# A change to a kernel

A Trainium2 kernel in raw Bass. Each change is traced through the code before it is run; then its result is given, and at the end why.

## The inputs

From the reference program:

~~~python
kernel_name = 'mk_macaron_d1_jaxref_r8_966d9e'
~~~

The reference program's inputs, by name, type and shape:

~~~text
L0_attn_hidden_states: float32 [16, 256, 128]
L0_attn_Wq: float32 [128, 128]
L0_attn_Wk: float32 [128, 128]
L0_attn_Wv: float32 [128, 128]
L0_attn_Wb: float32 [128, 4]
L0_attn_conv_q_w: float32 [128, 4]
L0_attn_conv_k_w: float32 [128, 4]
L0_attn_conv_v_w: float32 [128, 4]
L0_attn_ms_w3: float32 [128, 3]
L0_attn_ms_w15: float32 [128, 15]
L0_attn_ms_w31: float32 [128, 31]
L0_attn_kernel_mix_w: float32 [96, 32]
L0_attn_channel_mixer_w: float32 [128, 128]
L0_attn_fusion_w1: float32 [140, 256]
L0_attn_fusion_b1: float32 [256]
L0_attn_fusion_w2: float32 [256, 12]
L0_attn_fusion_b2: float32 [12]
L0_attn_o_norm_w: float32 [32]
L0_attn_Wo: float32 [128, 128]
L0_ffn_gate_w: float32 [8, 128]
L0_ffn_wi_gate: float32 [8, 512, 128]
L0_ffn_wi_up: float32 [8, 512, 128]
L0_ffn_wo: float32 [8, 128, 512]
~~~

## The kernel

This version passes the check below. Parts that the changes do not touch are left out, as marked.

~~~python
from contextlib import ExitStack
import numpy as np
import concourse.bass as bass
from concourse import mybir
F32 = mybir.dt.float32
F32R = mybir.dt.float32r
BF16 = mybir.dt.bfloat16
U32 = mybir.dt.uint32
ALU = mybir.AluOpType
ACT = mybir.ActivationFunctionType
AX = mybir.AxisListType
P = 128
BATCH, SEQ, D = 16, 256, 128
H, DH = 4, 32
CHUNK = 32
NT = BATCH * SEQ // P
# ... lines 17 to 19 left out
NCH = SEQ // CHUNK
QC = P // CHUNK
E, TOPK, F = 8, 2, 512
CAP = int(BATCH * SEQ / E * 1.25)
SLOTS = E * CAP
CT = CAP // P
HALF = CAP // 2
FT = F // P
# ... lines 28 to 31 left out
FAR = (LAGS - NEAR) // 2
GRP = 8
YB = NT
SEQS = GRP * P // SEQ
HALVES = 2
HCH = NCH // HALVES
NH = NCH * H
XW = SEQ + TAPS
VW = SEQ + LAGS + 1
ZW = SEQ + 2
NGRP = NT // GRP
NOUT = 3 * H
# ... lines 44 to 61 left out
def bc(ap, shape):
    return ap.to_broadcast(list(shape))
# ... lines 64 to 70 left out
    def sem(self, name):
        return self.ctx.enter_context(self.nc.semaphore(name))
# ... lines 73 to 83 left out
        self.part = m.sb("part", [P, NEAR + 3, D])
# ... lines 85 to 152 left out
    def __init__(self, eng, sem, base=0):
        self.eng, self.sem, self.base, self.n = eng, sem, base, 0
# ... lines 155 to 158 left out
def wait_apart(eng, sem, value, beat):
    eng.wait_ge(sem, value)
    eng.sem_inc(beat, 1)
def layernorm_stats(dve, link, stat, mv, tiles, varied, beat):
    for j, tile in enumerate(tiles):
        last = dve.bn_stats(stat[:, j, :], tile)
# ... lines 165 to 167 left out
        last = dve.bn_aggr(mv[:, j, :], stat[:, j, :])
    last.then_inc(varied, 1)
def scatter(pool, k, io, j, c, sent):
    pool.indirect_dma_start(io.queue[c], bass.IndirectOffsetOnAxis(ap=k.slot[:, j, c:c + 1], axis=0),
                            k.xn[:, j, :], None, bounds_check=SLOTS - 1, oob_is_err=False).then_inc(sent, 16)
def gather(pool, io, c, slot, dst, got):
    pool.indirect_dma_start(dst, None, io.rows[c], bass.IndirectOffsetOnAxis(ap=slot, axis=0)).then_inc(got, 16)
def route(nc, io, keep, name, raw=None):
# ... lines 176 to 178 left out
        sem = lambda s: m.sem(f"{name}_{s}")
        sb = lambda s, shape, dt=F32: m.sb(f"{name}_{s}", shape, dt)
        stat, mv = sb("stat", [P, GRP, 6]), sb("mv", [P, GRP, 2])
        std, rstd = sb("std", [P, GRP]), sb("rstd", [P, GRP])
# ... lines 183 to 185 left out
        top, index = sb("top", [P, GRP, 8]), sb("index", [P, GRP, 8], U32)
# ... lines 187 to 195 left out
        chain, beat = sem("chain"), sem("beat")
        varied, rooted, normed, turned = sem("varied"), sem("rooted"), sem("normed"), sem("turned")
        evac, scored, gapped, powered = sem("evac"), sem("scored"), sem("gapped"), sem("powered")
        counted, placed, slotted, sent = sem("counted"), sem("placed"), sem("slotted"), sem("sent")
        later = sem("later")
# ... lines 201 to 237 left out
            def statistics(g):
                if raw and g < 2:
                    dve.wait_ge(xgot[g], 16)
                layernorm_stats(dve, link, stat, mv, [k.x[:, g * GRP + j, :] for j in range(GRP)], varied, beat)
            def normalise(g):
                dve.wait_ge(rooted, g + 1)
                link(dve.reciprocal(rstd[:], std[:]))
                for j in range(GRP):
                    last = dve.tensor_scalar(xn[:, g * GRP + j, :], k.x[:, g * GRP + j, :],
                                             mv[:, j, 0:1], rstd[:, j:j + 1], ALU.subtract, ALU.mult)
                last.then_inc(normed, 1)
# ... lines 249 to 345 left out
def load_expert(sp, io, w, e, got):
    sp.dma_start(w[:].rearrange("p a b -> p (a b)"), io.wexp[bass.ds(e * P, P), :]).then_inc(got, 16)
def experts(nc, io, keep, name, raw=None):
    k = keep
    with ExitStack() as ctx:
        m = Memory(nc, ctx)
        sem = lambda s: m.sem(f"{name}_{s}")
        sb = lambda s, shape, dt=F32: m.sb(f"{name}_{s}", shape, dt)
        w = [k.w, sb("expert1", [P, 3, F])]
        xs = [sb(f"xs{i}", [P, CT, D]) for i in range(2)]
        xhi, xlo = ([sb(f"x{n}{i}", [P, CAP], F32R) for i in range(2)] for n in ("hi", "lo"))
        whi, wlo = ([sb(f"w{n}{i}", [P, 2, F], F32R) for i in range(2)] for n in ("hi", "lo"))
        sg = [sb(f"sg{i}", [P, HALF]) for i in range(2)]
        hid = [sb(f"hid{i}", [P, FT, CAP]) for i in range(2)]
        rows = [sb(f"rows{i}", [P, CT, D]) for i in range(2)]
# ... lines 361 to 372 stand in the diff
        stored = [[sem(f"stored{c}{i}") for i in range(2)] for c in range(TOPK)]
        sent, fetched = sem("sent"), sem("fetched")
# ... lines 375 to 545 stand in the diff
                    raw.fold_taps(pool, k, folded, stacked)
                if raw and i == 5:
# ... lines 548 to 550 left out
            pool.wait_ge(sent, 16 * NT)
# ... lines 552 to 558 stand in the diff
                    raw.split_lags(pool, k, folded)
            pool.wait_ge(fetched, 16 * NT)
def behind(eng, sem, value):
    if value > 0:
        eng.wait_ge(sem, value)
# ... lines 564 to 566 left out
        part = prod[:, 0:shape[1] * shape[2]].rearrange("p (i c) -> p i c", i=shape[1])
# ... lines 568 to 571 left out
def attention(nc, io, keep):
# ... lines 573 to 578 left out
    with ExitStack() as ctx:
        m = Memory(nc, ctx)
        sem = lambda s: m.sem("a_" + s)
        sb = lambda s, shape, dt=F32: m.sb("a_" + s, shape, dt)
        second = k.w[:].rearrange("p a b -> p (a b)")[:, 0:GRP * D].rearrange("p (j d) -> p j d", d=D)
        stat, mv = sb("stat", [P, GRP, 6]), sb("mv", [P, GRP, 2])
        std, rstd = sb("std", [P, GRP]), sb("rstd", [P, GRP])
        xhi, xlo = ([sb(f"x{n}{i}", [P, SEQS, XW], F32R) for i in range(2)] for n in ("hi", "lo"))
        kq = sb("kq", [P, 3, NCH, SEQS, CHUNK])
        v32 = sb("v32", [P, NCH, SEQS, CHUNK])
# ... lines 589 to 591 left out
        vh = sb("vh", [P, NCH, SEQS, DH])
# ... lines 593 to 595 left out
        ksum, beta, bvk = sb("ksum", [P, NH]), sb("beta", [P, NH]), sb("bvk", [P, 3, NH])
        low, nmat, inv = sb("low", [P, CHUNK, NH]), sb("nmat", [P, CHUNK, CHUNK]), sb("inv", [P, CHUNK, CHUNK])
        prod = sb("prod", [P, CHUNK * CHUNK // 4])
        solve_u = low[:].rearrange("p a b -> p (a b)").rearrange("p (g i) -> p g i", i=CHUNK)
        solve_w = nmat
        loc = [sb(f"loc{i}", [P, NH, CHUNK]) for i in range(2)]
        u, wT = sb("u", [P, NCH, SEQS, DH]), sb("wT", [P, NCH, SEQS, CHUNK])
        state = sb("state", [P, SEQS * DH])
# ... lines 604 to 614 left out
        rmv = sb("rmv", [P, GRP, 2])
# ... lines 616 to 618 left out
        best, index = sb("best", [P, GRP, 8]), sb("index", [P, GRP, 8], U32)
# ... lines 620 to 628 left out
        po = m.ps("a_po", [P, 2, 512])
        pc = m.ps("a_pc", [P, 512])
        pread, pstate = pc[:, 0:P], pc[:, P:2 * P]
# ... lines 632 to 634 left out
        gathered, combined, varied, rooted, normed = (sem(n) for n in ("gathered", "combined", "varied", "rooted",
                                                                       "normed"))
        turned, xhigh, xlow = sem("turned"), sem("xhigh"), sem("xlow")
        projected, bprojected, silued, tanhed, squared, sumsq, measured = (
            sem(n) for n in ("projected", "bprojected", "silued", "tanhed", "squared", "sumsq", "measured"))
# ... lines 640 to 646 stand in the diff
        zdone, zkept, chaned, mskept = sem("zdone"), sem("zkept"), sem("chaned"), sem("mskept")
        meaned, meanturned, meankept, meanlow, hidden, gelued = (
            sem(n) for n in ("meaned", "meanturned", "meankept", "meanlow", "hidden", "gelued"))
# ... lines 650 to 652 left out
        rvaried, rrooted, rnormed, rturned, revac, scored, read_scores = (
            sem(n) for n in ("rvaried", "rrooted", "rnormed", "rturned", "revac", "scored", "read_scores"))
        gapped, rpowered, counted, placed, posread, slotted, sent = (
            sem(n) for n in ("gapped", "rpowered", "counted", "placed", "posread", "slotted", "sent"))
        wgot = sem("wgot")
# ... lines 658 to 691 left out
        def _(pe):
            ident = k.const[:, C_ID:C_ID + P]
            def turn(a):
                pe.wait_ge(normed, a + 1)
                for b in range(2):
                    behind(pe, zkept, 4 * (a - 1) + 1 + b if a else 0)
                    for j in range(4):
                        mm = pe.transpose(pz[:, b, j * P:j * P + P], k.xn[:, a * GRP + b * 4 + j, :], ident)
                    mm.then_inc(turned, 1)
# ... lines 701 to 771 left out
            def turn_values(g, half):
                if half:
                    pe.wait_ge(vkept, 2 * g + 1)
                else:
                    behind(pe, posread, g)
                for i in range(HCH):
                    mm = pe.transpose(pp[:, 0, i * P:i * P + P], chunks(v32[:], half * HCH + i), ident)
                mm.then_inc(vturned, 1)
# ... lines 780 to 794 left out
            def solve_values(g, half):
                if half:
                    pe.wait_ge(ukept, 2 * g + 1)
                else:
                    pe.wait_ge(prepared, g + 1)
                    pe.wait_ge(vready, g + 1)
                    pe.wait_ge(masked, QUARTERS * g + QUARTERS)
                    behind(pe, oscaled, 2 * g)
                for i in range(HCH):
                    n = half * HCH + i
                    for s in range(SEQS):
                        at = (i * SEQS + s) * DH
                        for h in range(H):
                            mm = pe.matmul(pp[strip(h), 2, at:at + DH], solve_u[strip(h), n * SEQS + s, :],
                                           vh[strip(h), n, s, :], start=True, stop=True)
                mm.then_inc(usolved, 1)
            def solve_keys(g, half):
# ... lines 812 to 817 stand in the diff
                    for s in range(SEQS):
                        at = (i * SEQS + s) * CHUNK
                        for h in range(H):
                            mm = pe.matmul(po[strip(h), 1, at:at + CHUNK], kn[g % 2][strip(h), n, s, :],
                                           solve_w[strip(h), n * SEQS + s, :], start=True, stop=True)
                mm.then_inc(wsolved, 1)
            def read(g, n):
                if n == 0:
                    return
                pe.wait_ge(stated, 7 * g + n)
# ... lines 828 to 965 left out
            def stage(g):
# ... lines 967 to 977 left out
                def slot(f):
# ... lines 979 to 983 left out
                    if here and f == 3:
# ... lines 985 to 999 stand in the diff
                    if here and f == 15:
                        channels(2 * g + 1)
                    large(f, 1)
                for n in range(NCH):
# ... lines 1004 to 1009 left out
                assert not ahead or (at["keys"], at["values"]) == (KEYS, VALUES)
                assert not here or at["scales"] == SCALES
                part = 0
# ... lines 1013 to 1035 stand in the diff
                    output(2 * g)
# ... lines 1037 to 1054 stand in the diff
            pe.wait_ge(padded, 1)
            turn(0)
            for g in range(-1, NGRP):
# ... lines 1058 to 1064 left out
        def _(dve):
# ... lines 1066 to 1080 left out
            def statistics(a, mv, varied):
                for j in range(GRP):
                    last = dve.bn_stats(stat[:, j, :], tile(a, j))
                link(last)
                for j in range(GRP):
                    last = dve.bn_aggr(mv[:, j, :], stat[:, j, :])
                last.then_inc(varied, 1)
            def normalise(a, mv, std, rstd, rooted, normed):
                dve.wait_ge(rooted, a + 1)
                link(dve.reciprocal(rstd[:], std[:]))
                for j in range(GRP):
                    last = dve.tensor_scalar(k.xn[:, a * GRP + j, :], tile(a, j), mv[:, j, 0:1], rstd[:, j:j + 1],
                                             ALU.subtract, ALU.mult)
                last.then_inc(normed, 1)
            def low_rows(a, b):
                dve.wait_ge(xhigh, 2 * a + b + 1)
                part = lambda ap: ap[:, 2 * b:2 * b + 2, PAD:PAD + SEQ]
                dve.tensor_tensor(part(xlo[a % 2]), pz[:, b, :].rearrange("p (s l) -> p s l", s=2), part(xhi[a % 2]),
                                  ALU.subtract).then_inc(xlow, 1)
            def low_values(a, b):
                dve.wait_ge(vhigh, 2 * a + b + 1)
                part = lambda ap: ap[:, 2 * b:2 * b + 2, LAGS - 1:LAGS - 1 + SEQ].rearrange("p s (n c) -> p s n c", n=NCH)
                dve.tensor_tensor(part(vlo), v32[:, :, 2 * b:2 * b + 2, :].rearrange("p n s c -> p s n c"),
                                  part(vhi), ALU.subtract).then_inc(vlow, 1)
            flat = lambda ap: ap.rearrange("p n s c -> p (n s c)")
            both = lambda ap: ap.rearrange("p a b -> p (a b)")
            def cross_keys(a):
                dve.wait_ge(silued, UNITS * a + 2)
# ... lines 1109 to 1115 stand in the diff
                                  ALU.add).then_inc(ksummed, 1)
            def betas(a):
                dve.wait_ge(tanhed, 2 * a + 2)
                behind(dve, wsolved, 2 * a)
                link(dve.transpose(both(nmat[:]), both(low[:])))
                dve.tensor_scalar(beta[:], both(nmat[:])[:, 0:NH * CHUNK:CHUNK], 0.5, 0.5, ALU.mult, ALU.add)
            def weights(a):
                dve.wait_ge(krooted, a + 1)
                link(dve.reciprocal(ksum[:], ksum[:]))
                link(dve.tensor_tensor(bvk[:, 0, :], beta[:], ksum[:], ALU.mult))
                dve.scalar_tensor_tensor(bvk[:, 2, :], bvk[:, 0, :], -1.0, ksum[:], ALU.mult, ALU.mult)
                link(dve.tensor_tensor(bvk[:, 1, :], bvk[:, 0, :], ksum[:], ALU.mult))
            def mask(a, j):
# ... lines 1129 to 1133 left out
                dve.tensor_tensor(loc[a % 2][:, own, :], part(a % 2),
                                  bc(k.const[:, C_INC:C_INC + CHUNK].unsqueeze(1), lanes), ALU.mult).then_inc(masked, 1)
            def factors(a):
                dve.wait_ge(masked, QUARTERS * a + QUARTERS)
                dve.wait_ge(identified, a + 1)
                link(dve.transpose(both(nmat[:]), both(low[:])))
            def invert(a, first, last):
                substitute(dve, link, nmat, inv, prod, first, last)
            def query_lengths(a):
# ... lines 1143 to 1168 stand in the diff
            def scale_out(q):
                g, half = divmod(q, 2)
                dve.wait_ge(returned, q + 1)
                dve.tensor_tensor(delta[half][:].rearrange("p n (h d) -> p n h d", h=H),
                                  oback[half].rearrange("p (n h d) -> p n h d", n=HCH, h=H),
                                  bc(rn[g % 2][:, half * HCH:half * HCH + HCH, :].unsqueeze(3), [P, HCH, H, DH]),
                                  ALU.mult).then_inc(oscaled, 1)
            def means(q):
# ... lines 1177 to 1228 left out
            def add_output(q):
                g, half = divmod(q, 2)
                dve.wait_ge(done, q + 1)
                x = k.x[:, g * GRP:(g + 1) * GRP, :].rearrange("p (s f) d -> p s f d", f=HALVES)[:, :, half, :]
                dve.tensor_tensor(x, x, pp[:, 0, :].rearrange("p (s d) -> p s d", s=SEQS), ALU.add).then_inc(added, 1)
# ... lines 1234 to 1254 left out
            def assign(r):
                own = slice(r * GRP, (r + 1) * GRP)
                dve.wait_ge(placed, r + 1)
                dve.tensor_tensor(hits[:], pp[:, 0, 0:GRP * TOPK * E].rearrange("p (a b) -> p a b", b=E),
                                  hot[:].rearrange("p a b c -> p (a b) c"), ALU.mult).then_inc(posread, 1)
# ... lines 1260 to 1264 left out
                dve.tensor_scalar(k.slot[:, own, :], place[:], float(SLOTS), None, ALU.add).then_inc(slotted, 1)
                dve.wait_ge(rpowered, r + 1)
                link(dve.tensor_scalar(gap[:], ratio[:], 1.0, None, ALU.add))
# ... lines 1268 to 1327 stand in the diff
                    low_values(a, 1)
                if here:
# ... lines 1330 to 1377 stand in the diff
            for part in (vhi, vlo):
                dve.memset(part[:, :, 0:LAGS - 1].bitcast(F32), 0.0)
# ... lines 1380 to 1383 left out
            dve.sem_inc(padded, 1)
# ... lines 1385 to 1400 left out
        def _(act):
            def root_rows(a):
                act.wait_ge(varied, a + 1)
                act.activation(std[:], mv[:, :, 1], ACT.Sqrt, bias=k.eps[:, 0:1]).then_inc(rooted, 1)
# ... lines 1405 to 1485 left out
            def power(q):
                act.wait_ge(lowered, q + 1)
                act.activation(lg[q % 2][:], lg[q % 2][:], ACT.Exp).then_inc(powered, 1)
            def square(q):
                act.wait_ge(mixed, q + 1)
                act.activation(direct[:], delta[q % 2][:], ACT.Square).then_inc(sqd, 1)
            def root_mix(q):
                act.wait_ge(summed, q + 1)
                act.activation(ors[:], oss[:], ACT.Sqrt, bias=k.eps[:, 2:3], scale=1.0 / DH).then_inc(orooted, 1)
            def keep_mixture(q):
                act.wait_ge(oturned, q + 1)
                behind(act, done, q)
                act.activation(oT[:].rearrange("p s n c -> p n s c"),
                               mixback[q % 2].rearrange("p (n s c) -> p n s c", n=HCH, s=SEQS),
                               ACT.Copy).then_inc(okept, 1)
# ... lines 1501 to 1509 left out
            def stage(g):
# ... lines 1511 to 1524 left out
                if ahead:
# ... lines 1526 to 1529 left out
                    silu_queries(a, 0)
# ... lines 1531 to 1538 stand in the diff
                    keep_values(g, 0)
# ... lines 1540 to 1546 left out
                if ahead:
                    silu_values(a, 1)
# ... lines 1549 to 1578 stand in the diff
            high_rows(0, 1)
            for g in range(-1, NGRP):
# ... lines 1581 to 1586 left out
def collect(nc, io, keep):
    k = keep
    with ExitStack() as ctx:
# ... lines 1590 to 1593 left out
        added, stored = m.sem("cadded"), m.sem("cstored")
# ... lines 1595 to 1646 left out
        self.x, self.const, self.gate, self.wexp = given("x"), given("const"), given("gate"), given("wexp")
# ... lines 1648 to 1654 left out
        self.queue = [scratch(f"queue{c}", SLOTS, D) for c in range(TOPK)]
        self.rows = [scratch(f"rows{c}", SLOTS + 1, D) for c in range(TOPK)]
# ... lines 1657 to 1695 left out
~~~

## The check

Each version is built for the chip and then run in the instruction-level simulator with its race detector on. The run must end, and the outputs must be finite and agree with the reference within bounds. A version can fail by a data race, a semaphore race, a deadlock, NaN or inf, wrong values, a read of memory that it has not written, or a refusal by the build. The simulator fills memory that was never written with NaN and refuses most reads of bytes that still belong to an earlier tile.

## Change 1, to the kernel above

~~~diff
--- before.py
+++ after.py
@@ -361,12 +361,10 @@
         pt, po = m.ps(f"{name}_pt", [P, 2, 512]), m.ps(f"{name}_po", [P, 2, 512])
         pg = [m.ps(f"{name}_pg{i}", [P, 512]) for i in range(2)]
         pu = [m.ps(f"{name}_pu{i}", [P, 512]) for i in range(2)]
-        wgot = [sem(f"wgot{i}") for i in range(2)]
+        wgot, dgot = [sem(f"wgot{i}") for i in range(2)], [sem(f"dgot{i}") for i in range(2)]
         xgot = [sem(f"xgot{i}") for i in range(2)]
-        beat = sem("beat")
-        wfree, hfree = sem("wfree"), sem("hfree")
-        turned, evac, gued, silued = sem("turned"), sem("evac"), sem("gued"), sem("silued")
-        rounded, split = sem("rounded"), sem("split")
+        turned, evac, gued, silued, hidden = sem("turned"), sem("evac"), sem("gued"), sem("silued"), sem("hidden")
+        rounded, wsplit, xsplit = sem("rounded"), sem("wsplit"), sem("xsplit")
         if raw:
             based, folded, stacked = sem("based"), sem("folded"), sem("stacked")
         downed, rready = sem("downed"), sem("rready")
@@ -375,171 +373,169 @@
         block = ctx.enter_context(nc.Block())
         NQ = TOPK * E
         NB = 2 * FT
-        SPLIT_AT = (4, 6)
+        TURN_AT = 5
+        SPLIT_AT = (1, 3)
+        EVAC_AT = (5, 6)
         SCATTERS = (0, 5, 10, 15, 20, 24, 28, NT)
         @block.sync
         def _(sp):
-            sp.sem_inc(wgot[0], 16)
-            load_expert(sp, io, w[1], 1, wgot[1])
-            def load(c, e, par, weights=True):
-                q = c * E + e
-                wait_apart(sp, turned, q + 1, beat)
-                sp.dma_start(xs[par][:], io.queue[c][bass.ds(e * CAP, CAP), :].rearrange(
-                    "(s p) d -> p s d", p=P)).then_inc(xgot[par], 16)
-                if weights:
-                    wait_apart(sp, wfree, q - 1, beat)
-                    load_expert(sp, io, w[par], e, wgot[par])
-            def store(c, e, par):
-                q = c * E + e
-                wait_apart(sp, rready, 2 * q + 4, beat)
-                sp.dma_start(io.rows[c][bass.ds(e * CAP, CAP), :].rearrange("(s p) d -> p s d", p=P),
-                             rows[par][:]).then_inc(stored[c][par], 16)
+            def load_rows(q):
+                c, e = divmod(q, E)
+                if c and not e:
+                    sp.wait_ge(sent, 16 * NT)
+                behind(sp, turned, q - 1)
+                sp.dma_start(xs[q % 2][:], io.queue[c][e * CAP:(e + 1) * CAP, :].rearrange(
+                    "(s p) d -> p s d", p=P)).then_inc(xgot[q % 2], 16)
+            def load_gates(q):
+                e = q % E
+                sp.wait_ge(wsplit, 2 * (q - 2) + 2)
+                sp.dma_start(w[q % 2][:, 0:2, :].rearrange("p a b -> p (a b)"),
+                             io.wexp[e * P:(e + 1) * P, 0:2 * F]).then_inc(wgot[q % 2], 16)
+            def load_down(q):
+                e = q % E
+                sp.wait_ge(downed, 2 * (q - 2) + 2)
+                sp.dma_start(w[q % 2][:, 2, :], io.wexp[e * P:(e + 1) * P, 2 * F:3 * F]).then_inc(dgot[q % 2], 16)
+            def store(q):
+                c, e = divmod(q, E)
+                sp.wait_ge(rready, 2 * q + 2)
+                sp.dma_start(io.rows[c][e * CAP:(e + 1) * CAP, :].rearrange("(s p) d -> p s d", p=P),
+                             rows[q % 2][:]).then_inc(stored[c][q % 2], 16)
+            load_rows(0)
+            sp.dma_start(w[1][:].rearrange("p a b -> p (a b)"), io.wexp[P:2 * P, :]).then_inc(wgot[1], 16)
+            load_rows(1)
+            for q in range(NQ):
+                if q + 2 < NQ:
+                    load_gates(q + 2)
+                if q >= 1 and q + 1 < NQ:
+                    load_down(q + 1)
+                if q + 2 < NQ:
+                    load_rows(q + 2)
+                if q:
+                    store(q - 1)
+            store(NQ - 1)
             for c in range(TOPK):
-                if c:
-                    sp.wait_ge(sent, 16 * NT)
-                for e in range(2):
-                    load(c, e, e, weights=(c > 0))
-                    if c:
-                        store(c - 1, E - 2 + e, e)
-                with sp.Fori(1, E // 2) as ee:
-                    for par in range(2):
-                        load(c, ee * 2 + par, par)
-                        store(c, ee * 2 + par - 2, par)
-            for e in range(2):
-                store(TOPK - 1, E - 2 + e, e)
-            for par in range(2):
-                sp.wait_ge(stored[TOPK - 1][par], 16 * E // 2)
+                for par in range(2):
+                    sp.wait_ge(stored[c][par], 16 * E // 2)
         @block.tensor
         def _(pe):
-            pe.sem_inc(turned, 2)
-            def turn(q, par, half):
-                pe.wait_ge(xgot[par], 16 * half)
+            def turn(q):
+                pe.wait_ge(xgot[q % 2], 16 * (q // 2 + 1))
+                behind(pe, xsplit, 2 * q)
                 for s in range(CT):
-                    mm = pe.transpose(pt[:, s // 4, (s % 4) * P:(s % 4) * P + P], xs[par][:, s, :],
+                    mm = pe.transpose(pt[:, s // 4, (s % 4) * P:(s % 4) * P + P], xs[q % 2][:, s, :],
                                       k.const[:, C_ID:C_ID + P])
                 mm.then_inc(turned, 1)
-            def down(par, s):
+            def down(q, s):
+                par = q % 2
+                if s == 0:
+                    pe.wait_ge(hidden, NB * (q + 1))
+                    behind(pe, dgot[par], 16 * (q // 2))
+                if s % 4 == 0:
+                    behind(pe, rready, 2 * (q - 1) + 1 + s // 4 if q else 0)
                 for f in range(FT):
                     mm = pe.matmul(po[:, s // 4, (s % 4) * P:(s % 4) * P + P], hid[par][:, f, s * P:s * P + P],
                                    w[par][:, 2, f * P:f * P + P], start=(f == 0), stop=(f == FT - 1))
-                return mm
-            def queue(q, par, half, follow):
-                pe.wait_ge(evac, 2 * q + 2)
-                pe.wait_ge(split, 4 * q + 4)
-                for c in range(2):
-                    for f in range(FT):
-                        n = c * FT + f
-                        pe.wait_ge(hfree, q * NB + n + 1)
-                        cols = slice(c * HALF, c * HALF + HALF)
-                        fs = slice(f * P, f * P + P)
-                        for i, bank in enumerate((pg, pu)):
-                            out = bank[n % 2][:, 0:HALF]
-                            pe.matmul(out, whi[par][:, i, fs], xlo[par][:, cols], start=True, stop=False)
-                            pe.matmul(out, wlo[par][:, i, fs], xhi[par][:, cols], start=False, stop=False)
-                            pe.matmul(out, whi[par][:, i, fs], xhi[par][:, cols], start=False,
-                                      stop=True).then_inc(gued, 1)
-                if follow is not None:
-                    turn(q + 1, 1 - par, follow)
-                pe.wait_ge(rready, 2 * q + 2)
-                pe.wait_ge(hfree, q * NB + FT + 2)
-                for s in range(HALF // P):
-                    down(par, s)
-                pe.wait_ge(hfree, q * NB + NB + 2)
-                for s in range(HALF // P, CT):
-                    mm = down(par, s)
-                mm.then_inc(downed, 1)
-            turn(0, 0, 1)
+                if s in (3, CT - 1):
+                    mm.then_inc(downed, 1)
+            def gate_up(q, n):
+                par = q % 2
+                c, f = divmod(n, FT)
+                behind(pe, hidden, NB * q + n - 1)
+                cols = slice(c * HALF, c * HALF + HALF)
+                fs = slice(f * P, f * P + P)
+                for i, bank in enumerate((pg, pu)):
+                    out = bank[n % 2][:, 0:HALF]
+                    pe.matmul(out, whi[par][:, i, fs], xlo[par][:, cols], start=True, stop=False)
+                    pe.matmul(out, wlo[par][:, i, fs], xhi[par][:, cols], start=False, stop=False)
+                    pe.matmul(out, whi[par][:, i, fs], xhi[par][:, cols], start=False, stop=True).then_inc(gued, 1)
+            turn(0)
             if raw:
                 raw.mix(pe, k, pg[0]).then_inc(based, 1)
                 pe.wait_ge(folded, 1)
-            with pe.Fori(0, NQ // 2 - 1) as r:
-                queue(r * 2, 0, r + 1, r + 1)
-                queue(r * 2 + 1, 1, r + 1, r + 2)
-            queue(NQ - 2, 0, NQ // 2, NQ // 2)
-            queue(NQ - 1, 1, NQ // 2, None)
+            for q in range(NQ):
+                pe.wait_ge(xsplit, 2 * q + 2)
+                pe.wait_ge(wsplit, 2 * q + 2)
+                for n in range(NB):
+                    gate_up(q, n)
+                    if q and n < CT:
+                        down(q - 1, n)
+                    if n == TURN_AT and q + 1 < NQ:
+                        turn(q + 1)
+            for s in range(CT):
+                down(NQ - 1, s)
         @block.scalar
         def _(act):
-            def evacuate(q, par):
-                act.wait_ge(turned, q + 3)
+            def evacuate(q):
+                par = q % 2
+                act.wait_ge(turned, q + 1)
                 act.activation(xhi[par][:, 0:512], pt[:, 0, :], ACT.Copy).then_inc(evac, 1)
                 act.activation(xhi[par][:, 512:CAP], pt[:, 1, 0:CAP - 512], ACT.Copy).then_inc(evac, 1)
-            def high(par, half, i):
-                act.wait_ge(wgot[par], 16 * half)
+            def high(q, i):
+                par = q % 2
+                if q:
+                    act.wait_ge(wgot[par], 16 * ((q + 1) // 2))
                 act.activation(whi[par][:, i, :], w[par][:, i, :], ACT.Copy).then_inc(rounded, 1)
-            def queue(q, par, follow):
+            high(0, 0)
+            high(0, 1)
+            evacuate(0)
+            for q in range(NQ):
                 for n in range(NB):
                     act.wait_ge(gued, 2 * (q * NB + n) + 1)
                     act.activation(sg[n % 2][:], pg[n % 2][:, 0:HALF], ACT.Silu).then_inc(silued, 1)
-                    if follow is not None and n in SPLIT_AT:
-                        high(1 - par, follow, SPLIT_AT.index(n))
-                if follow is not None:
-                    evacuate(q + 1, 1 - par)
-            high(0, 1, 0)
-            high(0, 1, 1)
-            evacuate(0, 0)
-            with act.Fori(0, NQ // 2 - 1) as r:
-                queue(r * 2, 0, r + 1)
-                queue(r * 2 + 1, 1, r + 2)
-            queue(NQ - 2, 0, NQ // 2)
-            queue(NQ - 1, 1, None)
+                    if q + 1 < NQ and n in SPLIT_AT:
+                        high(q + 1, SPLIT_AT.index(n))
+                    if q + 1 < NQ and n == TURN_AT:
+                        evacuate(q + 1)
         @block.vector
         def _(dve):
-            dve.sem_inc(hfree, 2)
-            dve.sem_inc(rready, 2)
-            def low_weights(q, par, i):
+            def low_weights(q, i):
+                par = q % 2
                 dve.wait_ge(rounded, 2 * q + i + 1)
-                dve.tensor_tensor(wlo[par][:, i, :], w[par][:, i, :], whi[par][:, i, :], ALU.subtract).then_inc(split, 1)
-            def low_rows(q, par):
+                dve.tensor_tensor(wlo[par][:, i, :], w[par][:, i, :], whi[par][:, i, :], ALU.subtract).then_inc(wsplit, 1)
+            def low_rows(q):
+                par = q % 2
                 dve.wait_ge(evac, 2 * q + 1)
-                dve.tensor_tensor(xlo[par][:, 0:512], pt[:, 0, :], xhi[par][:, 0:512], ALU.subtract).then_inc(split, 1)
+                dve.tensor_tensor(xlo[par][:, 0:512], pt[:, 0, :], xhi[par][:, 0:512], ALU.subtract).then_inc(xsplit, 1)
                 dve.wait_ge(evac, 2 * q + 2)
                 dve.tensor_tensor(xlo[par][:, 512:CAP], pt[:, 1, 0:CAP - 512], xhi[par][:, 512:CAP],
-                                  ALU.subtract).then_inc(split, 1)
-            def queue(q, par, follow=True):
-                for n in range(NB):
-                    c, f = n // FT, n % FT
-                    dve.wait_ge(silued, q * NB + n + 1)
-                    dve.wait_ge(gued, 2 * (q * NB + n) + 2)
-                    dve.tensor_tensor(hid[par][:, f, c * HALF:c * HALF + HALF], sg[n % 2][:],
-                                      pu[n % 2][:, 0:HALF], ALU.mult).then_inc(hfree, 1)
-                    if follow and n in SPLIT_AT:
-                        low_weights(q + 1, 1 - par, SPLIT_AT.index(n))
-                if follow:
-                    low_rows(q + 1, 1 - par)
-                dve.wait_ge(downed, q + 1)
-                dve.sem_inc(wfree, 1)
-            def evacuate(q, par):
-                flat = rows[par][:].rearrange("p a b -> p (a b)")
-                dve.tensor_copy(flat[:, 0:512], po[:, 0, :]).then_inc(rready, 1)
-                dve.tensor_copy(flat[:, 512:CAP], po[:, 1, 0:CAP - 512]).then_inc(rready, 1)
+                                  ALU.subtract).then_inc(xsplit, 1)
+            def evacuate(q, half):
+                c, e = divmod(q, E)
+                flat = rows[q % 2][:].rearrange("p a b -> p (a b)")
+                dve.wait_ge(downed, 2 * q + half + 1)
+                if half:
+                    dve.tensor_copy(flat[:, 512:CAP], po[:, 1, 0:CAP - 512]).then_inc(rready, 1)
+                else:
+                    if q >= 2:
+                        before = (q - 2) // E
+                        dve.wait_ge(stored[before][q % 2], 16 * ((q - 2) % E // 2 + 1))
+                    dve.tensor_copy(flat[:, 0:512], po[:, 0, :]).then_inc(rready, 1)
             if raw:
                 dve.wait_ge(based, 1)
                 dve.tensor_copy(raw.base[:].rearrange("p a b -> p (a b)"), pg[0][:, 0:3 * D]).then_inc(folded, 1)
-            low_weights(0, 0, 0)
-            low_weights(0, 0, 1)
-            low_rows(0, 0)
-            for c in range(TOPK):
-                for e in range(2):
-                    queue(c * E + e, e)
-                    if c:
-                        dve.wait_ge(stored[c - 1][e], 16 * E // 2)
-                    evacuate(c * E + e, e)
-                last = E // 2 - c
-                with dve.Fori(1, last) as r:
-                    for par in range(2):
-                        q = c * E + r * 2 + par
-                        queue(q, par)
-                        dve.wait_ge(stored[c][par], r * 16)
-                        evacuate(q, par)
-            for par in range(2):
-                queue(NQ - 2 + par, par, follow=(par == 0))
-                dve.wait_ge(stored[TOPK - 1][par], (E // 2 - 1) * 16)
-                evacuate(NQ - 2 + par, par)
+            low_weights(0, 0)
+            low_weights(0, 1)
+            low_rows(0)
+            for q in range(NQ):
+                for n in range(NB):
+                    c, f = divmod(n, FT)
+                    dve.wait_ge(silued, q * NB + n + 1)
+                    dve.wait_ge(gued, 2 * (q * NB + n) + 2)
+                    dve.tensor_tensor(hid[q % 2][:, f, c * HALF:c * HALF + HALF], sg[n % 2][:],
+                                      pu[n % 2][:, 0:HALF], ALU.mult).then_inc(hidden, 1)
+                    if q and n in EVAC_AT:
+                        evacuate(q - 1, EVAC_AT.index(n))
+                    if q + 1 < NQ and n in SPLIT_AT:
+                        low_weights(q + 1, SPLIT_AT.index(n))
+                if q + 1 < NQ:
+                    low_rows(q + 1)
+            evacuate(NQ - 1, 0)
+            evacuate(NQ - 1, 1)
         @block.gpsimd
         def _(pool):
             for i in range(len(SCATTERS) - 1):
                 if i:
-                    pool.wait_ge(wfree, i)
+                    pool.wait_ge(evac, 2 * i + 2)
                 for j in range(SCATTERS[i], SCATTERS[i + 1]):
                     scatter(pool, k, io, j, 1, sent)
                 if raw and i == 3:
@@ -552,7 +548,7 @@
             for par in range(2):
                 pool.wait_ge(stored[0][par], 16 * E // 2)
             for i in range(E):
-                pool.wait_ge(wfree, E + i)
+                pool.wait_ge(evac, 2 * (E + i) + 2)
                 for j in range(i * NT // E, (i + 1) * NT // E):
                     gather(pool, io, 0, k.slot[:, j, 0:1], k.xn[:, j, :], fetched)
                 if raw and i == 0:
@@ -640,7 +636,7 @@
         ksquared, ksummed, krooted, identified = (sem(n) for n in ("ksquared", "ksummed", "krooted", "identified"))
         vlow, vhigh = sem("vlow"), sem("vhigh")
         kkept, vready, vturned, vkept = sem("kkept"), sem("vready"), sem("vturned"), sem("vkept")
-        grammed, masked, prepared = sem("grammed"), sem("masked"), sem("prepared")
+        grammed, masked, prepared, weighted = sem("grammed"), sem("masked"), sem("prepared"), sem("weighted")
         usolved, ukept, wsolved, wkept = sem("usolved"), sem("ukept"), sem("wsolved"), sem("wkept")
         reads, subbed, updated, stated, outs = (sem(n) for n in ("reads", "subbed", "updated", "stated", "outs"))
         crossed, returned, oscaled = sem("crossed"), sem("returned"), sem("oscaled")
@@ -812,6 +808,7 @@
                 if half:
                     pe.wait_ge(wkept, 2 * g + 1)
                 else:
+                    pe.wait_ge(weighted, g + 1)
                     behind(pe, crossed, 2 * g)
                 for i in range(HCH):
                     n = half * HCH + i
@@ -985,15 +982,15 @@
                         solve_keys(g, 1)
                     if behind_it and f == 4:
                         route_score(r)
-                    if behind_it and f == 6:
+                    if behind_it and f == 8:
                         route_count(r)
-                    if ahead and f in (6, 8, 10, 12):
-                        gram(a, f // 2 - 3)
-                    if ahead and f in (5, 7):
-                        lengths(a, f // 2 - 2)
-                    if here and f in (9, 11):
-                        turn_values(g, f // 2 - 4)
-                    if here and f == 10:
+                    if ahead and f in (6, 7, 8, 9):
+                        gram(a, f - 6)
+                    if ahead and f in (5, 10):
+                        lengths(a, f // 5 - 1)
+                    if here and f in (11, 12):
+                        turn_values(g, f - 11)
+                    if here and f == 11:
                         turn_outputs(2 * g)
                     if here and f == 13:
                         turn_means(2 * g)
@@ -1013,23 +1010,23 @@
                 filler = lambda count: scales(2 * a, part, count) if ahead else 0
                 if here:
                     hide(2 * g, 0)
+                    turn_outputs(2 * g + 1)
                     hide(2 * g, 1)
                 part = filler(6)
                 if here:
-                    turn_outputs(2 * g + 1)
-                part = filler(12)
-                if here:
                     logits(2 * g)
+                part = filler(6)
+                if here:
+                    turn_means(2 * g + 1)
                 part = filler(9)
-                if here:
-                    turn_means(2 * g + 1)
-                part = filler(12)
                 if here:
                     hide(2 * g + 1, 0)
                     hide(2 * g + 1, 1)
-                part = filler(9)
+                part = filler(12)
                 if here:
                     logits(2 * g + 1)
+                part = filler(12)
+                if here:
                     turn_mixture(2 * g)
                 part = filler(9)
                 if here:
@@ -1037,18 +1034,18 @@
                 part = filler(SCALES)
                 if ahead:
                     channels(2 * a)
-                if here:
-                    turn_mixture(2 * g + 1)
                 if g + 2 < NGRP:
                     turn(g + 2)
+                if here:
+                    turn_mixture(2 * g + 1)
                 if ahead:
                     solve_values(a, 0)
                 if here:
                     output(2 * g + 1)
                 if ahead:
                     solve_keys(a, 0)
-            KEYS_AT = (9, 6, 9, 6, 12, 12)
-            SCALES_AT = (0, 0, 0, 0, 0, 0, 7, 8, 8, 8, 9, 9, 10, 10)
+            KEYS_AT = (12, 8, 12, 8, 14)
+            SCALES_AT = (0, 0, 0, 0, 0, 8, 7, 7, 7, 7, 8, 8, 8, 9)
             SCALES_ALONE = (5, 4, 6, 4, 6, 6, 6, 6, 6, 6, 6, 6, 2)
             VALUES_AT = (0, 0, 0, 0, 0, 0, 0, 0, 0, 0, 0, 0, 0, 0, 12, 12)
             VALUES_FIRST = (0, 0, 0, 0, 0, 0, 8, 8, 8)
@@ -1109,7 +1106,9 @@
                 dve.transpose(flat(kn[a % 2][:]), flat(kq[:, 1, :, :, :])).then_inc(kkept, 1)
             def cross_values(a):
                 dve.wait_ge(silued, UNITS * a + 6)
-                dve.transpose(flat(vh[:]), flat(v32[:])).then_inc(vready, 1)
+                link(dve.transpose(flat(vh[:]), flat(v32[:])))
+                heads = vh[:].rearrange("p n s d -> p (n s) d")
+                dve.tensor_tensor(heads, heads, bc(bvk[:, 0, :].unsqueeze(2), [P, NH, DH]), ALU.mult).then_inc(vready, 1)
             def sum_keys(a):
                 dve.wait_ge(ksquared, a + 1)
                 dve.tensor_reduce(ksum[:], both(inv[:]).rearrange("p (m d) -> p m d", d=DH), AX.X,
@@ -1143,26 +1142,25 @@
                 dve.wait_ge(measured, a + 1)
                 dve.reciprocal(rn[a % 2][:], root[:])
             def prepare(a):
-                link(dve.transpose(solve_u.rearrange("p g i -> p i g"), inv[:]))
-                weight = lambda i: bc(bvk[:, i, :].unsqueeze(2), [P, NH, CHUNK])
-                link(dve.tensor_tensor(solve_w[:], solve_u, weight(1), ALU.mult))
-                dve.tensor_tensor(solve_u, solve_u, weight(0), ALU.mult).then_inc(prepared, 1)
+                dve.transpose(solve_u.rearrange("p g i -> p i g"), inv[:]).then_inc(prepared, 1)
+                dve.wait_ge(prepared, a + 1)
+                dve.tensor_tensor(solve_w[:], solve_u, bc(bvk[:, 1, :].unsqueeze(2), [P, NH, CHUNK]),
+                                  ALU.mult).then_inc(weighted, 1)
             def keep_w(g, half):
                 dve.wait_ge(wsolved, 2 * g + half + 1)
                 dve.tensor_copy(flat(wT[:, half * HCH:half * HCH + HCH, :, :]), po[:, 1, :]).then_inc(wkept, 1)
-            def scan(g, n):
+            def subtract(g, n):
+                if n in (1, HCH):
+                    dve.wait_ge(ukept, 2 * g + 1 + n // HCH)
+                dve.wait_ge(reads, 7 * g + n)
+                now = u[:, n, :, :].rearrange("p s d -> p (s d)")
+                dve.tensor_tensor(now, now, pread, ALU.subtract).then_inc(subbed, 1)
+            def advance(g, n):
+                dve.wait_ge(updated, 7 * g + n + 1)
                 if n:
-                    if n in (1, HCH):
-                        dve.wait_ge(ukept, 2 * g + 1 + n // HCH)
-                    dve.wait_ge(reads, 7 * g + n)
-                    now = u[:, n, :, :].rearrange("p s d -> p (s d)")
-                    dve.tensor_tensor(now, now, pread, ALU.subtract).then_inc(subbed, 1)
-                if n < NCH - 1:
-                    dve.wait_ge(updated, 7 * g + n + 1)
-                    if n:
-                        dve.tensor_tensor(state[:], state[:], pstate, ALU.add).then_inc(stated, 1)
-                    else:
-                        dve.tensor_copy(state[:], pstate).then_inc(stated, 1)
+                    dve.tensor_tensor(state[:], state[:], pstate, ALU.add).then_inc(stated, 1)
+                else:
+                    dve.tensor_copy(state[:], pstate).then_inc(stated, 1)
             def cross_outputs(q):
                 dve.wait_ge(outs, 4 * q + 4)
                 dve.transpose(flat(oraw), po[:, q % 2, :]).then_inc(crossed, 1)
@@ -1268,60 +1266,79 @@
                 link(dve.reciprocal(share[:, :, 0], gap[:]))
                 link(dve.tensor_tensor(share[:, :, 1], share[:, :, 0], ratio[:], ALU.mult))
                 link(dve.scalar_tensor_tensor(k.share[:, own, :], share[:], 0.5, valid[:], ALU.mult, ALU.mult))
-            def between(g, n):
+            def even(g, n):
                 a, r = g + 1, g - 1
-                ahead, here, past = a < NGRP, g >= 0, r >= 0
+                ahead, here, past, later = a < NGRP, g >= 0, r >= 0, g + 2 < NGRP
+                if past and n == 0:
+                    statistics(r, rmv, rvaried)
+                if here and later and n == 1:
+                    combine(g + 2, 1)
+                if ahead and n == 2:
+                    sum_keys(a)
+                if ahead and n == 3:
+                    weights(a)
+                    mask(a, 0)
+                if ahead and n == 4:
+                    mask(a, 2)
+                if past and n == 5:
+                    assign(r)
+                if here and n == 6:
+                    scale_out(2 * g)
+                if ahead and n == 6:
+                    invert(a, 4, 7)
+                if here and n == 7:
+                    means(2 * g)
+            def odd(g, n):
+                a, r = g + 1, g - 1
+                ahead, here, past, later = a < NGRP, g >= 0, r >= 0, g + 2 < NGRP
                 if past and n == 0:
                     normalise(r, rmv, rstd1, rrstd, rrooted, rnormed)
-                if here and g + 2 < NGRP and n == 0:
+                if here and later and n == 0:
                     combine(g + 2, 0)
-                if here and g + 2 < NGRP and n == 1:
-                    combine(g + 2, 1)
                 if ahead and n == 1:
                     cross_keys(a)
+                if here and later and n == 1:
+                    statistics(g + 2, mv, varied)
                 if here and n == 2:
                     keep_w(g, 1)
                 if past and n == 2:
                     pick(r)
+                if ahead and n == 2:
+                    betas(a)
+                if ahead and n == 3:
+                    mask(a, 1)
+                if past and n == 3:
                     one_hot(r)
-                if ahead and n == 2:
-                    sum_keys(a)
-                if ahead and n == 3:
-                    betas(a)
-                    weights(a)
-                if ahead and n >= 3 and n < 7:
-                    mask(a, n - 3)
-                if past and n == 4:
-                    assign(r)
+                if ahead and n == 4:
+                    mask(a, 3)
+                    factors(a)
                 if here and n == 4:
                     cross_outputs(2 * g)
-                if ahead and n == 4:
+                if ahead and n == 5:
                     query_lengths(a)
-                if here and n == 5:
-                    scale_out(2 * g)
-                if here and n == 6:
-                    means(2 * g)
+                    invert(a, 0, 4)
+                if here and later and n == 5:
+                    normalise(g + 2, mv, std, rstd, rooted, normed)
                 if ahead and n == 6:
-                    factors(a)
-                    invert(a, 0, 3)
+                    invert(a, 7, 11)
                 if here and n == 7:
                     low_means(2 * g)
                 if ahead and n == 7:
-                    invert(a, 3, 8)
+                    low_values(a, 0)
             def stage(g):
                 a, r = g + 1, g - 1
                 ahead, here, past, later = a < NGRP, g >= 0, r >= 0, g + 2 < NGRP
                 if past:
                     dve.wait_ge(added, 2 * r + 2)
-                    statistics(r, rmv, rvaried)
                 if here:
                     keep_w(g, 0)
                 for n in range(NCH):
-                    if here:
-                        scan(g, n)
-                    between(g, n)
-                if ahead:
-                    low_values(a, 0)
+                    if here and n:
+                        subtract(g, n)
+                    even(g, n)
+                    if here and n < NCH - 1:
+                        advance(g, n)
+                    odd(g, n)
                 if here:
                     cross_outputs(2 * g + 1)
                 if ahead:
@@ -1330,48 +1347,49 @@
                     scale_out(2 * g + 1)
                     means(2 * g + 1)
                 if ahead:
-                    invert(a, 8, 12)
+                    cross_values(a)
+                    invert(a, 11, 12)
                 if here:
                     lower(2 * g)
                     low_means(2 * g + 1)
                 if ahead:
-                    invert(a, 12, 16)
+                    invert(a, 12, 14)
                 if here:
                     mixture(2 * g)
                 if ahead:
-                    invert(a, 16, 20)
+                    invert(a, 14, 17)
                 if here:
                     sums(2 * g)
                     lower(2 * g + 1)
                 if ahead:
-                    invert(a, 20, 24)
+                    invert(a, 17, 19)
                 if here:
                     rescale(2 * g)
                     mixture(2 * g + 1)
                 if ahead:
-                    invert(a, 24, 28)
+                    invert(a, 19, 23)
                 if here:
                     sums(2 * g + 1)
                     add_output(2 * g)
                 if ahead:
-                    invert(a, 28, CHUNK - 1)
+                    invert(a, 23, 27)
                 if here:
                     rescale(2 * g + 1)
-                if later and not here:
+                if ahead:
+                    invert(a, 27, CHUNK - 1)
+                if not here:
                     combine(1, 0)
                     combine(1, 1)
-                if later:
-                    statistics(g + 2, mv, varied)
-                if ahead:
-                    cross_values(a)
+                    statistics(1, mv, varied)
+                if ahead:
                     prepare(a)
-                if later:
-                    normalise(g + 2, mv, std, rstd, rooted, normed)
-                if here:
-                    add_output(2 * g + 1)
+                if not here:
+                    normalise(1, mv, std, rstd, rooted, normed)
                 if later:
                     for b in range(2):
                         low_rows(g + 2, b)
+                if here:
+                    add_output(2 * g + 1)
             for i in range(2):
                 dve.memset(xhi[i][:, :, 0:PAD].bitcast(F32), 0.0)
                 dve.memset(xlo[i][:, :, 0:PAD].bitcast(F32), 0.0)
@@ -1531,8 +1549,11 @@
                 if past:
                     route_power(r)
                 if ahead:
+                    silu_queries(a, 1)
                     root_keys(a)
-                    silu_queries(a, 1)
+                if here and later:
+                    root_rows(g + 2)
+                if ahead:
                     measure(a)
                 if here:
                     keep_far(2 * g + 1)
@@ -1549,30 +1570,30 @@
                 if here:
                     gelu(2 * g, 0)
                     gelu(2 * g, 1)
-                if ahead:
-                    keep_far(2 * a)
-                if here:
                     keep_means(2 * g + 1)
                     power(2 * g)
+                if here:
                     gelu(2 * g + 1, 0)
                     gelu(2 * g + 1, 1)
+                if ahead:
+                    keep_far(2 * a)
+                if here:
                     square(2 * g)
+                    power(2 * g + 1)
                     root_mix(2 * g)
                     keep_mixture(2 * g)
-                    power(2 * g + 1)
+                    square(2 * g + 1)
+                    root_mix(2 * g + 1)
                 if ahead:
                     keep_near(2 * a)
                     keep_scales(2 * a)
-                if here:
-                    square(2 * g + 1)
-                    root_mix(2 * g + 1)
-                if later:
-                    root_rows(g + 2)
-                if here:
-                    keep_mixture(2 * g + 1)
+                if not here:
+                    root_rows(1)
                 if later:
                     high_rows(g + 2, 0)
                     high_rows(g + 2, 1)
+                if here:
+                    keep_mixture(2 * g + 1)
             act.wait_ge(padded, 1)
             root_rows(0)
             high_rows(0, 0)
~~~

### Trace

1. Inventory, in diff order.
- Experts, semaphores: `beat`, `wfree`, `hfree` and `split` go. `dgot`, `hidden`, `wsplit` and `xsplit` come in.
- Experts, sync: loops unrolled over q=0..15. Gate and down weights load separately into `w[q%2]`.
- Experts, tensor: `down(q-1, n)` is interleaved with `gate_up(q, n)`, on `po`, `pg`, `pu`, `pt`.
- Experts, scalar and vector: weight split at n=1,3, row evacuation at n=5, output copies at n=5,6.
- Experts, gpsimd: paced by `evac`.
- Attention, new `weighted`: `solve_keys` waits on it. The factor `bvk[:, 0, :]` moves from `solve_u` to `vh`.
- Attention, tensor: slots of `route_count`, `gram`, `lengths`, `turn_values`, `turn_outputs` move, the tail is reordered, and the counts change.
- Attention, vector: `scan` becomes `subtract`/`advance`, and `between` becomes `even`/`odd`.
- Attention, scalar: several calls are reordered.

2. Expert weight counts. `high(1)` waits `wgot[1]` for 16, the whole first load. `high(2)` needs `wgot[0]` at 16 from `load_gates(2)`, and `high(3)` needs `wgot[1]` at 32. `down(2)` waits `dgot[0]` at 16, and `down(15)` waits `dgot[1]` at 112, the seventh odd load. `load_gates(4)` waits `wsplit` 6, so load 2 was already consumed. The Trainium skill warns about two DMAs in flight on one semaphore; that does not arise here.

3. Do the expert PSUM banks hold? CAP=640, CT=5, NB=8. `gate_up(q,n)` waits `hidden` 8q+n-1, the product n-2 in the same bank; for q=1, n=0 that is 7, product 6. `down` increments `downed` at s=3 and s=4. `po` bank 0 is rewritten after `rready` 2(q-1)+1, and bank 1 after 2(q-1)+2. `turn(q+1)` waits `xsplit` 2q+2. Each bank has a guard.

4. Buffers and stores. `hid[q%2]` is rewritten after `gued` of q, behind all of `down(q-2)` on the tensor queue, where matmuls complete in order. `whi` and `xhi` are protected the same way. `evacuate(8,0)` waits `stored[0][0]` 64, and `evacuate(10,0)` waits `stored[1][0]` 16. Those totals match.

5. Could sync and gpsimd block each other at q=8? `load_rows(8)` waits `sent` 512, and the last scatter batch waits `evac` 14, from `evacuate(6)` during q=5. Its rows were loaded before. No cycle follows from the printed lines.

6. The solve. Scaling row (h,c) of `vh` by `bvk[:, 0, g]` equals scaling the same partition of `solve_u`, because the contraction runs over partitions. `cross_values(a)` comes after `weights(a)`. The old readers of `vh` are finished, since `subtract(g, 4)` waits `ukept` 2g+2. `solve_w` is written after the wait on `prepared`, and `solve_keys` waits `weighted`. The operands are legal SBUF views.

7. Counts. KEYS_AT totals 54 before and after. SCALES_AT totals 69 before and after. The `invert` ranges join as 0-4-7-11-12-14-17-19-23-27-31.

8. How do tensor slots pair with vector steps? `VALUES_AT` has 16 entries and slot 15 is named, while the loop is `for n in range(NCH)` with NCH=8, so step n holds slots 2n and 2n+1. Its body, lines 1004 to 1009, is left out. `read(g, n)` must be called there with n itself, given its `if n == 0: return`. The new placements agree: `gram` at slots 6,7,8,9 against `mask` at even 3, odd 3, even 4, odd 4.

9. The rule for each move. `read(g, n+1)` waits `stated` 7g+n+1, given by `advance(g, n)`, and vector `subtract(g, n+1)` waits `reads` 7g+n+1. For n < 7, anything slots 2n or 2n+1 need must therefore be produced by `odd(g, n)` at the latest, and by `even(g, n)` for a slot that stands ahead of update n in the tensor queue. `route_count` at 8 needs `one_hot`, at odd 3. `turn_values` at 11 needs `posread` from `assign`, at even 5. `turn_outputs` at 11 needs `crossed`, at odd 4. `lengths` at 10 feeds `query_lengths` at odd 5. These all respect it.

10. `turn_means(2 * g)` stays at `f == 13`, that is n=6. It transposes what `means(2 * g)` makes. Its body is not printed, but the names `meaned, meanturned` give the handshake. `means` was at n=6 in `between`, where `scan(g, 6)` needs read 6 and update 6. It now reads `if here and n == 7: means(2*g)` in `even`, behind `subtract(g, 7)`.

11. Follow g=0. The tensor queue finishes read 6 and update 6, then reaches slot 13 and waits for `meaned` 1. The vector queue runs `advance(0, 6)` (`stated` 7), `odd(0, 6)` with `invert(a, 7, 11)`, then `subtract(0, 7)`, which waits `reads` 7. Only `read(0, 7)` gives the seventh increment, and it stands behind slot 13 in the tensor queue. `means(0)` stands behind `subtract(0, 7)`. Neither queue can advance. Placing the read between or after the two slots of a step changes nothing, since read 7 still belongs to n=7.

12. Remaining places. In the tail, `turn(g+2)` waits `zkept` from scalar's `keep_scales` region, behind `root_mix(2g+1)`. That needs `sums(2g+1)`, whose tensor work, `logits(2g+1)`, was issued earlier. `power(2g+1)` before `root_mix(2g)` fits vector's `lower(2g+1)` before `rescale(2g)`. `high_rows` before `keep_mixture(2g+1)` matches the tensor order. `factors` at odd 4 now waits `identified` before `assign` at even 5; the producer's order is left out and is not guessed at.

13. Weighing. Expert code and algebra close on their waits. The `means` move makes a circular wait in stage g=0 on every schedule, provided `turn_means` waits for `means` as the names say. No earlier fault was found, so the forecast is a hang in attention.

Verdict before the run: it deadlocks (chance of passing: 14 in 100).

### Result

The version deadlocked.

~~~text
DeadlockException: Deadlock detected!
simulate(): machine quiescent with 8 timeline(s) still parked — deadlock:
  Core 0: PE waits for DVE, DVE waits for PE.
  Core 0: PE is stuck at I-5074 (EventSemaphore, just before kernel.py:894): a_meaned (Sem193) is 0 and must be >= 1. DVE I-9365 (TensorCopy, kernel.py:1187) would add 1, but comes 6 instructions after I-9356, where DVE is stuck; 7 more instructions would add to it.
  Core 0: DVE is stuck at I-9356 (TensorTensor, kernel.py:1157): a_reads (Sem181) is 6 and must be >= 7. PE I-5099 (Matmult, kernel.py:831) would add 1, but comes 24 instructions after I-5074, where PE is stuck; 21 more instructions would add to it.
  Core 0: ACT is stuck at I-10710 (EventSemaphore, just before kernel.py:1487): a_zdone (Sem189) is 3 and must be >= 4. PE I-5082 (Matmult, kernel.py:752) would add 1, but comes 8 instructions after I-5074, where PE is stuck; 12 more instructions would add to it.
  Core 0: SP is stuck at I-3520 (DMACopy, kernel.py:347): a_combined (Sem149) is 3 and must be >= 4. DVE I-9590 (EventSemaphore, just before kernel.py:1161) would add 1, but comes 148 instructions after I-9356, where DVE is stuck.
  Core 0: PL is stuck at I-3632 (Memset, kernel.py:672): a_ksummed (Sem164) is 2 and must be >= 3. DVE I-9615 (TensorReduce, kernel.py:1114) would add 1, but comes 168 instructions after I-9356, where DVE is stuck; 1 more instruction would add to it.
~~~

## Trying a fix

Steps 10 and 11 found this: PE at `a_meaned` 0 of 1 is slot 13, DVE at `a_reads` 6 of 7 is `subtract(0, 7)`, with `means(0)` behind it. `means(2 * g)` must precede that subtract; odd step 6 supplies this after `scale_out` and leaves PE and ACT orders alone.

~~~diff
--- before.py
+++ after.py
@@ -1287,6 +1287,4 @@
                 if ahead and n == 6:
                     invert(a, 4, 7)
-                if here and n == 7:
-                    means(2 * g)
             def odd(g, n):
                 a, r = g + 1, g - 1
@@ -1320,4 +1318,6 @@
                 if here and later and n == 5:
                     normalise(g + 2, mv, std, rstd, rooted, normed)
+                if here and n == 6:
+                    means(2 * g)
                 if ahead and n == 6:
                     invert(a, 7, 11)
~~~

`means(2 * g)` now follows `scale_out(2 * g)` and `advance(g, 6)`, so `meaned` rises without read 7 and slot 13 can proceed. No count changes. A hidden second fault remains possible: `weights(a)` waits `krooted` behind `route_power(r)` on ACT, while `one_hot(r)` now follows it, harmful only if `gapped` comes from `one_hot`. The reordered tail has not run with a live group either. The other printed waits close, so a pass is more likely than not. Chance of passing: 77 in 100.

The patched version passed the check.

The pass confirms that the circular wait is gone and that the reordered tail closes; the patched version was not run on a chip. The patch cures the fault and gives up only the later place of `means(2 * g)`, which again precedes `subtract(g, 7)`. The worry over `gapped` guessed at left-out lines, and no deadlock came of it. Moving `turn_means(2 * g)` to slot 14 could serve only if `read(g, 7)` stands ahead of that slot in the tensor queue; the loop body that would show it is left out.

## Why change 1 failed

The rule comes from the code and the message: a producer queued behind a wait must not be needed ahead of the increment that ends that wait. Before the change, `means(2 * g)` ran at n=6 in `between`, after `scan(g, 6)` and ahead of the wait for read 7. The cycle lies in the semaphores and queue orders of the program itself, so a chip would hang too.

The trace in hindsight. The cause is the one forecast. Step 11 decided it, with steps 9 and 10 giving the rule and the moved call. The sums 54 and 69, `evac` 14, `stored` 64 and 16, and `dgot` 112 also recount.

Step 8 inferred the pairing of slots with steps from a left-out loop body, and step 10 took the `meaned` handshake from names. The message settles both as far as slot 13 is concerned. Step 12 guessed where `zkept` is raised and left `identified` open. The patched version passes with `factors` and the tail unchanged, which settles for the simulator only that neither blocks.

To carry over. When work is moved between steps of two engines that hand a recurrence back and forth, check for each wait that its producer is queued before its own engine's next recurrence wait, if the increment for that recurrence wait stands behind the first wait.
